# A change to a kernel

A Trainium2 kernel in raw Bass. Each change is traced through the code before it is run; then its result is given, and at the end why.

## The inputs

The reference program's inputs, by name, type and shape:

~~~text
L0_attn_x: float32 [1, 4096, 256]
L0_attn_w_in_local: float32 [768, 256]
L0_attn_b_in_local: float32 [768]
L0_attn_w_out_local: float32 [256, 256]
L0_attn_b_out_local: float32 [256]
L0_attn_w_in_global: float32 [768, 256]
L0_attn_b_in_global: float32 [768]
L0_attn_w_out_global: float32 [256, 256]
L0_attn_b_out_global: float32 [256]
L0_ffn_gate_weight: float32 [32, 256]
L0_ffn_e_score_correction_bias: float32 [32]
L0_ffn_experts_gate_up: float32 [32, 256, 256]
L0_ffn_experts_down: float32 [32, 256, 128]
L0_ffn_shared_gate_w: float32 [256, 256]
L0_ffn_shared_up_w: float32 [256, 256]
L0_ffn_shared_down_w: float32 [256, 256]
~~~

## The kernel

This version passes the check below. Parts that the changes do not touch are left out, as marked.

~~~python
from contextlib import ExitStack
import numpy as np
import concourse.bass as bass
from concourse import mybir
F32 = mybir.dt.float32
I32 = mybir.dt.int32
U32 = mybir.dt.uint32
ALU = mybir.AluOpType
ACT = mybir.ActivationFunctionType
X_AXIS = mybir.AxisListType.X
P = 128
D = 256
KC = D // P
T = 4096
NT = T // P
E = 32
I = 128
SI = 256
TOPK = 6
# ... lines 20 to 23 left out
HALF = 0.5
SEG = 64
NSEG = T // SEG
HL, HDL = 8, 32
HG, HDG = 4, 64
EPS = 1e-5
ROW = D + 2 * E
# ... lines 31 to 37 stand in the diff
    if isinstance(value, int) and value <= 0:
        return
    eng.wait_ge(sem, value)
def by_pairs(eng, n, body):
    body(0, 0)
    body(1, 1)
    with eng.Fori(1, n // 2) as pair:
        body(pair * 2, 0)
        body(pair * 2 + 1, 1)
# ... lines 47 to 60 left out
class Steps:
    def __init__(self, eng, sem):
        self.eng, self.sem, self.base, self.n = eng, sem, 0, 0
    def rebase(self, base):
        self.base, self.n = base, 0
    def did(self, ins):
        ins.then_inc(self.sem, 1)
        self.n += 1
    def sync(self):
        self.eng.wait_ge(self.sem, self.base + self.n)
    def then(self, ins):
        self.did(ins)
        self.sync()
def build(nc, x_in, gate_t, gate_bias, wgu_in, wdn_in, wsg_in, wsu_in, wsd_in,
          wi_l, bi_l, wo_l, bo_l, wi_g, bi_g, wo_g, bo_g, out):
    ctx = ExitStack()
    with ctx:
        def sb(name, shape, dt=F32):
            return ctx.enter_context(nc.sbuf_tensor(name, shape, dt))
        def sem(name):
            return ctx.enter_context(nc.semaphore(name))
        rows_dram = nc.dram_tensor("dispatch_rows", [E * CAP, ROW], F32).ap()
        answers_dram = nc.dram_tensor("answers", [T * TOPK, D], F32).ap()
        xnt_dram = nc.dram_tensor("normed_transposed", [NT, P, D], F32).ap()
        wgu = sb("wgu", [P, KC, E * 2 * I])
        wdn = sb("wdn", [P, E * D])
# ... lines 87 to 97 left out
        ident = sb("ident", [P, P])
        ones = sb("ones", [P, P])
        before = sb("before", [P, P])
# ... lines 101 to 103 left out
        iota_e = sb("iota_e", [P, E])
        iota_cap = sb("iota_cap", [P, E])
        iota_thr = sb("iota_thr", [P, E])
        iota_blk = sb("iota_blk", [P, 2])
# ... lines 108 to 127 left out
        mrep = sb("mrep", [P, 2, E + 8 - TOPK])
        slotm = sb("slotm", [P, 2, E])
        nth = sb("nth", [P, 2, E])
        sel = sb("sel", [P, 3, E])
        cw = sb("cw", [P, 2, E])
        csum = sb("csum", [P, 3, 2])
# ... lines 134 to 141 stand in the diff
        rows = blk
        xbt = sb("xbt", [P, 2, D])
        sg = sb("sg", [P, 2, I])
        hb = sb("hb", [P, 2, I])
# ... lines 146 to 171 left out
        diag_twice = flat[:, E * E:E * E + 2 * P].rearrange("p (h b) -> p h b", h=2)
        skip = flat[:, E * E + 2 * P:E * E + 4 * P]
        more_rows = flat[:, E * E + 4 * P:E * E + 4 * P + 4 * ROW].rearrange("p (q r) -> p q r", q=4)
        more_answers = flat[:, 0:4 * D].rearrange("p (q d) -> p q d", q=4)
        def block_rows(q):
            return blk[:, q, :] if q < 4 else more_rows[:, q - 4, :]
        def block_answers(q):
# ... lines 179 to 184 stand in the diff
            v = flat[:, at[0]:at[0] + n]
            at[0] += n
            if len(shape) == 2:
# ... lines 188 to 190 left out
        kt = sb("kt", [P, 2, 2 * P])[:]
        qt = [t[:].rearrange("p j s -> p (j s)").rearrange("p (m n) -> p m n", m=2) for t in (hsh, ssg)]
        ssub = share(HL, SEG)
# ... lines 194 to 209 left out
        vv = sb("vv", [P, 2, D])
# ... lines 211 to 213 left out
        prob = sb("prob", [P, HL, SEG])
# ... lines 215 to 223 left out
        ps = ctx.enter_context(nc.psum_tensor("ps", [P, 8, 512], F32))
# ... lines 225 to 230 left out
        consts = sem("consts")
        vstep = sem("vector_step")
        vpassed = sem("vector_passed")
# ... lines 234 to 239 stand in the diff
                self.xn = s("rt_xn")
                self.xt = s("rt_xt")
                self.xts = s("rt_xts")
                self.store = [s("rt_store0"), s("rt_store1")]
                self.lg = s("rt_lg")
                self.ex = s("rt_ex")
                self.sel = s("rt_sel")
                self.rk = s("rt_rk")
# ... lines 248 to 254 stand in the diff
                    self.sh_sg = s("sh_sg")
                    self.sh_h = s("sh_h")
                    self.sh_d = s("sh_d")
# ... lines 258 to 263 stand in the diff
                s = lambda name: sem(f"{name}_{n}")
                self.cnt = s("tb_diag")
# ... lines 266 to 272 stand in the diff
                self.staged = s("ex_staged")
                self.gu = s("ex_gu")
                self.sg = s("ex_sg")
# ... lines 276 to 282 stand in the diff
                s = lambda name: sem(f"{name}_{n}")
                self.ans = [[s(f"cb_ans{part}_{j}") for j in range(2)] for part in range(2)]
                self.early = s("cb_early")
                self.xs = [s(f"cb_xs{q}") for q in range(2)]
                self.gu = s("cb_gu")
# ... lines 288 to 303 left out
        X = [ExpertSems(n) for n in range(2)]
# ... lines 305 to 359 left out
        def load_experts(sp, p):
# ... lines 361 to 363 left out
            for k in range(2):
                sp.dma_start(rows_dram[bass.ds(p * (2 * CAP) + k * CAP, P), :], padt[:]).then_inc(padded, 16)
            sp.dma_start(wdn[:, bass.ds(p * (2 * D), 2 * D)], wdn_in[:, bass.ds(p * (2 * D), 2 * D)]
                         ).then_inc(ld_exp, 16)
            for c in range(KC):
                part = bass.ds(p * (4 * I), 4 * I)
                sp.dma_start(wgu[:, c, part], wgu_in[c][:, part]).then_inc(ld_exp, 16)
        def sp_route(sp, s, more=None):
# ... lines 372 to 382 left out
            with sp.Fori(1, NT // 2) as p:
                pair(p)
        def sp_experts(sp, r, s):
            sp.wait_ge(s.tab, 1)
            for q in range(4):
# ... lines 388 to 404 stand in the diff
                sp.wait_ge(x.scat[q], 16 * (NB // ANSWERS))
            for i in range(NT):
                j = i % 3
# ... lines 408 to 421 left out
        def sp_combine(sp, x, s):
# ... lines 423 to 434 left out
            for q in range(ANSWERS):
                sp.wait_ge(x.scat[q], 16 * (NB // ANSWERS))
            for i in range(NT):
                load_answers(i)
                p = i // 2
                if i == 1:
                    sp.wait_ge(x.tx, NB)
                    sp.wait_ge(x.pick, 2 * NB)
                    load_pair(8)
                    load_pair(9)
                elif i % 2 and 9 <= p + 1 < NT // 2 - 2:
                    sp.wait_ge(s.gu, p + 1)
# ... lines 447 to 452 left out
        def make_consts(pool):
# ... lines 454 to 462 left out
            pool.affine_select(out=ident[:], in_=ones[:], compare_op=ALU.is_equal, fill=0.0, base=0,
                               pattern=[[-1, P]], channel_multiplier=1).then_inc(consts, 1)
            pool.affine_select(out=before[:], in_=ones[:], compare_op=ALU.is_gt, fill=0.0, base=0,
                               pattern=[[1, P]], channel_multiplier=-1).then_inc(consts, 1)
            for g in range(2):
                st.then(pool.memset(share_of[g * SEG:(g + 1) * SEG, g:g + 1], 1.0 / SEG))
            pool.sem_inc(consts, 1)
            def iota(dst, pattern, first, mul):
                pool.iota(dst, pattern=pattern, base=first, channel_multiplier=mul,
# ... lines 472 to 478 stand in the diff
        N_CONST = 9
        def pool_route_fours(pool, s):
            def pair(p, q0):
                pool.wait_ge(s.slots, p + 1)
                pool.wait_ge(s.rx, p + 1)
                pool.sem_inc(s.take, 1)
                for m in range(2 * TOPK):
                    if m == 4 and pair_exists(p + 2) and not (isinstance(p, int) and p == 0):
                        pool.wait_ge(s.xn, p * 2 + 6)
                        pool.sem_inc(s.take, 1)
                    if m == 8 and pair_exists(p + 1):
                        pool.wait_ge(s.sel, p + 2)
                        pool.sem_inc(s.take, 1)
# ... lines 492 to 496 left out
        def pool_route_paced(pool, s):
            def step_of(i, k):
                return ((a_s, i + 1), (a_o, i), (a_qk, i + 3), (a_out, i), (a_v, i + 2), (a_pt, i + 1))[k]
            def pair(p, q0):
                pool.wait_ge(s.slots, p + 1)
                pool.wait_ge(s.rx, p + 1)
                pool.sem_inc(s.take, 1)
                for t in range(2):
                    i = p * 2 + (6 + t)
                    for k in range(TOPK):
                        if exists(i):
                            event, value = step_of(i, k)
                            if not isinstance(value, int) or value <= NT:
                                pool.wait_ge(event, value)
                                pool.sem_inc(s.take, 1)
# ... lines 512 to 520 left out
        def pool_experts(pool, s):
            with pool.Fori(0, NB // ANSWERS) as g:
                for q in range(ANSWERS):
                    pool.wait_ge(s.y, g * ANSWERS + (q + 1))
                    pool.sem_inc(s.take, 1)
# ... lines 526 to 534 left out
        def pool_combine(pool, s):
            def body(i, j):
                for k, sums in enumerate((two_sums[j][:, 0, :], two_sums[j][:, 1, :], third_sum[j])):
                    pool.wait_ge(s.red, i * 2 + (1 if k < 2 else 2))
                    if k:
                        pool.wait_ge(s.part, i * 3 + k)
                    pool.sem_inc(ppassed, 1)
                    pool.tensor_tensor(xtile(i), xtile(i), sums, ALU.add).then_inc(s.part, 1)
# ... lines 543 to 549 left out
        def mm(out_, lhs, rhs, start=True, stop=True):
            return nc.tensor.matmul(out_, lhs, rhs, start=start, stop=stop)
        def pe_route_t(pe, s, i, q, bank=RT):
# ... lines 553 to 588 left out
        def pe_route(pe, s):
# ... lines 590 to 600 left out
            def body(p, k):
                if isinstance(p, int) and p == 0:
                    pe_route_rk(pe, s, p, VO)
                    pe_shared_gu(pe, s, 1, 1)
                    transposed(1, 1 - k)
                    for t in range(2):
                        pe_shared_dn(pe, s, t, t)
                    gate_up(1)
                    pe.wait_ge(s.rkr, 1)
                    pe_route_rk(pe, s, 1, VO)
                    return
                transposed(p + 1, 1 - k)
                if not (isinstance(p, int) and p == 1):
                    pe.wait_ge(s.rkr, p)
                    pe_route_rk(pe, s, p, VO)
                for t in range(2):
                    pe_shared_dn(pe, s, p * 2 + t, t)
                gate_up(p + 1)
# ... lines 619 to 625 left out
        def pe_table(pe, s):
            pe.wait_ge(s.cnt, 1)
            for k in range(4):
                m = mm(ps[:, 0, k * P:(k + 1) * P], ones[:], diag[:, k, :])
            for h in range(2):
                m = mm(ps[:, 1, h * P:(h + 1) * P], ones[:], diag_twice[:, h, :])
            m.then_inc(s.bc, 1)
        TX, GU, DN = 0, 2, 6
# ... lines 634 to 642 stand in the diff
                b = q % LOADS
                pe.wait_ge(s.ld[b], loaded(s, n, b))
# ... lines 645 to 653 stand in the diff
                        for c in range(KC):
                            g = mm(ps[:, GU + q % 4, half * P:(half + 1) * P],
# ... lines 656 to 670 stand in the diff
        def pe_experts_run(pe, s):
# ... lines 672 to 681 stand in the diff
                if p < 8:
                    pe.wait_ge(s.early, 16 * len(FETCHED))
                elif p < NT // 2 - 1:
                    pe.wait_ge(s.xs[p % 2], 16 * ((p - 8) // 2 + 1))
                positive(pe, s.h, p - 1)
                for k in range(4):
                    for c in range(KC):
                        m = mm(ps[:, 2 * (p % 2) + k // 2, (k % 2) * 2 * P:(k % 2 + 1) * 2 * P].rearrange(
                            "p (i t) -> p i t", i=2), wsgu[:, c, k * P:(k + 1) * P],
                            pair_rows(p)[:, :, c * P:(c + 1) * P], start=(c == 0), stop=(c == KC - 1))
                m.then_inc(s.gu, 1)
            def down(i):
                pe.wait_ge(s.h, i // 2 + 1)
                positive(pe, s.sum, i - 3)
                for c in range(SI // P):
                    at_ = c * 2 * P + (i % 2) * P
# ... lines 698 to 706 left out
        def pe_sum(pe, s):
            def body(i, q):
                j = i % 3
                four = sums_of[j][0]
                pe.wait_ge(s.ans[0][j], 16 * (i // 3 + 1))
                positive(pe, s.sum, i - 3)
                for k in range(4):
                    m = mm(ps[:, q, 0:D], ident[:], four[:, k * D:(k + 1) * D], start=(k == 0), stop=(k == 3))
                m.then_inc(s.four, 1)
# ... lines 716 to 803 left out
        def pe_qk(pe, n, half, done, k, bank=QK):
# ... lines 805 to 823 left out
        def pe_t2(pe, i, bank=T2, at_=AFTER_S):
# ... lines 825 to 830 left out
        def pe_out(pe, i):
            pe.wait_ge(a_ots, i + 1)
            positive(pe, a_x2, i)
            first = isinstance(i, int) and i < 2
# ... lines 835 to 844 left out
        def pe_mix(pe, i, j):
# ... lines 846 to 848 left out
            for g in range(2):
                for r in range(4):
                    for half, bank in enumerate((HD, VO)):
                        keys, at_ = slice(half * SEG, (half + 1) * SEG), g * P + r * HDL
# ... lines 853 to 855 left out
        def pe_attend(pe, i, j, k, between):
            def turn(place):
                if place in between:
                    between[place]()
# ... lines 860 to 901 left out
        def pe_pass_b(pe, s, last_means):
            def body(p, k):
                def first():
                    if pair_exists(p - 2):
                        pe.wait_ge(s.ex, p - 1)
                    pe_route_t(pe, s, p * 2 - 2, 2 * (1 - k))
                def ranks():
                    if pair_exists(p - 2):
                        pe.wait_ge(a_ex, min(p * 2 + 2, NT) if isinstance(p, int) else p * 2 + 2)
                        pe_route_rk(pe, s, p - 2, RK_ATTEND)
                def second():
                    pe_route_lg(pe, s, p * 2 - 2, 2 * (1 - k))
                    pe_route_t(pe, s, p * 2 - 1, 2 * (1 - k) + 1)
                def before_prob():
                    ranks()
                    if pair_exists(p - 1):
                        second()
                odd = {}
                odd["before prob"] = before_prob
                if pair_exists(p - 1):
                    odd["after v"] = first
                    odd["last"] = lambda: pe_route_lg(pe, s, p * 2 - 1, 2 * (1 - k) + 1)
                if pair_exists(p - 3):
                    pe.wait_ge(s.rkr, p - 2)
                if pair_exists(p):
                    even = {}
                    if isinstance(p, int) and p < 2:
                        even, more = beside[2 * p], beside[2 * p + 1]
                        odd = {place: (lambda a=odd.get(place), b=more.get(place): [f() for f in (a, b) if f])
                               for place in ("after scores", "after qk", "after v", "before prob", "last")}
                    pe_attend(pe, p * 2, 0, k, even)
                    pe_attend(pe, p * 2 + 1, 1, k, odd)
                else:
                    if p == NT // 2:
                        pe_mix(pe, NT - 1, 1)
                        pe_out(pe, NT - 1)
                    ranks()
                    if pair_exists(p - 1):
                        first()
                        second()
                        odd["last"]()
            beside = [{"after scores": lambda: pe_t2(pe, 3, EARLY, 0), "after qk": last_means,
                       "before prob": lambda: pe.wait_ge(g_v, 1)},
# ... lines 945 to 949 left out
        def act_route_xt(act, s, i, q, bank=RT):
            j = q % 2
            act.wait_ge(s.xt, i + 1)
# ... lines 953 to 956 left out
            act.copy(xnt[:, j, :], ps[:, bank, 0:D]).then_inc(s.xts, 1)
# ... lines 958 to 962 left out
        def act_route_rows(act, s, p, k):
# ... lines 964 to 966 left out
            act.copy(rows[:, 2 * k:2 * k + 2, 0:D], xn[:, 2 * k:2 * k + 2, :]).then_inc(s.rx, 1)
        def act_route(act, s):
# ... lines 969 to 978 left out
            def body(p, k):
                if isinstance(p, int) and p == 0:
                    act_route_rows(act, s, p, k)
                    shared(p)
                    transposed(p + 1, 1 - k)
                else:
                    shared(p)
                    transposed(p + 1, 1 - k)
                    act_route_rows(act, s, p, k)
# ... lines 988 to 990 left out
            pairs_by_two(act, body, NT // 2)
        def act_experts(act, s):
            def xt_copy(n, j):
                act.wait_ge(s.tx, n + 1)
                positive(act, s.gu, n - 1)
                act.copy(xbt[:, j, :], ps[:, TX + j, 0:D]).then_inc(s.xt, 1)
            expert = [act.alloc_register(f"staged_expert{j}_{s.n}") for j in range(2)]
            def stage(n, j):
# ... lines 999 to 1004 stand in the diff
                positive(act, s.h, n - 1)
# ... lines 1006 to 1013 stand in the diff
            for j in range(2):
                act.reg_load(expert[j], itab[0:1, j:j + 1])
            xt_copy(0, 0)
            stage(0, 0)
            xt_copy(1, 1)
            stage(1, 1)
# ... lines 1020 to 1030 stand in the diff
                positive(act, s.h, p - 1)
                act.activation(pair_ssg[p % 2], ps[:, 2 * (p % 2), :], ACT.Silu).then_inc(s.sg, 1)
        def act_exp_table(act, x):
            act.wait_ge(x.h, NB)
            act.activation(sg[:, 0, 0:1], ones[:, 0:1], ACT.Exp)
        def act_late(act):
            for t in range(2):
                act.copy(late[t][:].rearrange("s (g t) -> s g t", g=2),
                         ident[0:NSEG, 2 * t:2 * t + 2].unsqueeze(2).to_broadcast([NSEG, 2, SEG])
                         ).then_inc(late_s, 1)
        def act_seg_exp(act):
            act.wait_ge(g_v, 4)
            act.activation(seg_sub[0:NSEG, 0:HG, :], seg_sub[0:NSEG, HG:2 * HG, :], ACT.Exp,
                           scale=float(HDG) ** -0.5).then_inc(g_a, 1)
        def act_v(act, i, j):
            act.wait_ge(a_v, i + 1)
            positive(act, a_o, i - 1)
            act.copy(vv[:, j, :], ps[:, VO, V0:V0 + D]).then_inc(a_vs, 1)
        def act_qk(act, p, half, k, bank=QK):
            act.wait_ge(a_qk, p * 2 + 1 + half)
# ... lines 1051 to 1057 left out
        def act_heads(act, i):
            act.wait_ge(a_o, i + 1)
            positive(act, a_out, i)
            act.copy(ot.rearrange("p (c q) -> p c q", c=KC), ps[:, HD:VO + 1, 0:P]).then_inc(a_ots, 1)
# ... lines 1062 to 1064 left out
        def act_xt(act, i, n, bank=T2, at_=AFTER_S):
            act.wait_ge(a_xt, i + 1)
            positive(act, a_v, i - 3)
            act.copy(rows_t(n), ps[:, bank, at_:at_ + D]).then_inc(a_xts, 1)
        def act_prob(act, i):
            act.wait_ge(a_pt, i + 1)
            positive(act, a_o, i)
            act.copy(pt.rearrange("p (g r) q -> p g (r q)", g=2), ps[:, QK:QK + 2, 0:4 * SEG]).then_inc(a_pts, 1)
        def act_attend(act, i, p, j, k, between):
            def turn(place):
                if place in between:
                    between[place]()
# ... lines 1077 to 1082 left out
            for h in range(HL):
                r, c = h % 4, h // 4
                at_ = 2 * r + c
                a = act.activation(ssub[:, at_, :], ps[:, r, c * SEG:(c + 1) * SEG], ACT.Exp,
                                   bias=nmax[:, h:h + 1], scale=float(HDL) ** -0.5,
                                   accum_out=psum_[:, at_:at_ + 1])
# ... lines 1089 to 1098 left out
        def act_pass_b(act, s):
            def body(p, k):
                even, odd = {}, {}
                if isinstance(p, int) and p == 1:
                    even["first"] = lambda: act_seg_exp(act)
                if pair_exists(p - 2):
                    even["first"] = lambda: act_route_ex(act, s, p - 2)
                if pair_exists(p - 1):
                    odd["after v"] = lambda: act_route_xt(act, s, p * 2 - 2, 2 * (1 - k))
                def last():
                    if pair_exists(p - 1):
                        act_route_xt(act, s, p * 2 - 1, 2 * (1 - k) + 1)
                    if pair_exists(p - 2):
                        act_route_rows(act, s, p - 2, k)
                odd["last"] = last
                if pair_exists(p):
                    act_attend(act, p * 2, p, 0, k, even)
                    act_attend(act, p * 2 + 1, p, 1, k, odd)
                else:
                    act_route_ex(act, s, p - 2)
                    if p == NT // 2:
                        act_prob(act, NT - 1)
                        act_heads(act, NT - 1)
                        for t in range(2):
                            act_route_xt(act, s, p * 2 - 2 + t, 2 * (1 - k) + t)
                    act_route_rows(act, s, p - 2, k)
# ... lines 1125 to 1134 left out
        def inverse_root(st, var, y, a, b, steps=3):
# ... lines 1136 to 1152 left out
        def v_statistics(v, st, i, n, steps=3, at=0):
# ... lines 1154 to 1162 left out
            which = slice(at, at + n)
# ... lines 1164 to 1236 left out
        def v_pairs(v, st, body, last, steps, rest=2):
# ... lines 1238 to 1250 left out
        def v_route(v, st, s):
# ... lines 1252 to 1255 left out
            def hidden(p):
                for t in range(2):
                    v.wait_ge(s.sh_sg, p * 2 + t + 1)
                    positive(v, s.sh_d, p * 2 + t - 1)
                    v.tensor_tensor(hsh[:, t, :], ssg[:, t, :], ps[:, SHARED_GU + t, SI:2 * SI],
                                    ALU.mult).then_inc(s.sh_h, 1)
            def add_shared(p):
                for t in range(2):
                    v.wait_ge(s.sh_d, p * 2 + t + 1)
                    v.scalar_tensor_tensor(out=xtile(p * 2 + t), in0=ps[:, SHARED_DN + t, 0:D], scalar=HALF,
                                           in1=xtile(p * 2 + t), op0=ALU.mult, op1=ALU.add).then_inc(s.sh_x, 1)
            def body(p, k):
                if isinstance(p, int) and p == 0:
                    v_norm(v, s, 1, 1, 2)
                    v_route_groups(v, st, s, 0)
                    v_route_six(v, st, s, 0)
                    v_route_weights(v, st, s, 0, 0)
                    v_route_ranks(v, st, s, 0, VO)
                    v_route_slots(v, st, s, 0, 0)
                    hidden(0)
                    v.wait_ge(ld_x[1], 16)
                    statistics(2)
                    v_norm(v, s, 2, 0, 0)
                    v_route_groups(v, st, s, 1)
                    v_route_six(v, st, s, 1)
                    v_route_weights(v, st, s, 1, 1)
                    v_route_ranks(v, st, s, 1, VO)
                    v_route_slots(v, st, s, 1, 1)
                    add_shared(0)
                    return
                if isinstance(p, int) and p == 1:
                    hidden(1)
                    add_shared(1)
                    v.wait_ge(ld_x[2], 16)
                    return
                if pair_exists(p + 1):
                    v_norm(v, s, p + 1, 1 - k, 2 - 2 * k)
                v_route_groups(v, st, s, p)
                v_route_six(v, st, s, p)
                hidden(p)
                v_route_ranks(v, st, s, p, VO)
                v_route_weights(v, st, s, p, k)
                v_route_slots(v, st, s, p, k)
                add_shared(p)
                if k == 0:
                    statistics(p + 2)
            v.wait_ge(ld_x[0], 16)
            v_statistics(v, st, 0, 2)
            v_norm(v, s, 0, 0, 0)
# ... lines 1305 to 1345 stand in the diff
            start = st.base + st.n
            st.rebase(start)
            def pick(n, q):
                b = q % LOADS
                v.wait_ge(s.ld[b], loaded(s, n, b))
                positive(v, s.pick, n * 2)
                positive(v, s.y, n - 3)
                for k, (col, out_) in enumerate(((COL_W, wcol), (COL_DEST, dcol))):
                    v.scalar_tensor_tensor(
                        out=picked[:, k, :], in0=iota_e[:], scalar=etab[:, bass.ds(n, 1)],
                        in1=block_rows(b)[:, col:col + E], op0=ALU.is_equal, op1=ALU.mult,
                        accum_out=out_[:, q:q + 1]).then_inc(s.pick, 1)
            def step(n, q, m=None):
                j = q % 2
                if m is None or n < NB:
                    v.wait_ge(s.sg, n + 1)
                    positive(v, s.d, n - 1)
                    v.tensor_tensor(hb[:, j, :], ps[:, GU + q % 4, P:2 * P], sg[:, j, :], ALU.mult).then_inc(s.h, 1)
                if m is None or n >= 2:
                    at_, k = (q + 6) % 8, (q + 6) % 8 % ANSWERS
# ... lines 1366 to 1368 left out
                    st.did(v.tensor_tensor(didx[:, k:k + 1], dcol[:, at_:at_ + 1], skip[:, bass.ds(n - 2, 1)], ALU.add))
                    v.wait_ge(s.d, n - 1)
                    v.wait_ge(s.pick, n * 2 - 2)
                    v.tensor_scalar(block_answers(k), ps[:, DN + j, 0:D], wcol[:, at_:at_ + 1], None, ALU.mult).then_inc(s.y, 1)
                    st.sync()
                if m is None or n + 2 < NB:
                    pick(n + 2, (q + 2) % 8)
            pick(0, 0)
# ... lines 1377 to 1388 stand in the diff
                v.wait_ge(s.pair, i + 1)
                v.tensor_tensor(xtile(i), sums_of[i % 3][1][:, 0:D], xtile(i), ALU.add).then_inc(s.own, 1)
            def stats_of(i):
# ... lines 1392 to 1394 left out
                st.did(v.bn_stats(stats[:], xtile(i)))
# ... lines 1396 to 1399 left out
            def roots(g, turn):
# ... lines 1401 to 1405 left out
                else:
                    newton(st, rstd4[:], a, b, 1)
                    if turn == 3:
# ... lines 1409 to 1413 left out
                        v.scalar_tensor_tensor(out=minus_mean[:, four, :], in0=share_rstd[:, four, :], scalar=-1.0,
                                               in1=mv[:, four, 0:1].to_broadcast([P, 4, 2]),
                                               op0=ALU.mult, op1=ALU.mult).then_inc(m_w, 1)
            def final(i, q):
                v.wait_ge(s.own, i + 1)
                v.wait_ge(s.four, i + 1)
                v.tensor_tensor(xtile(i), ps[:, q, 0:D], xtile(i), ALU.add).then_inc(s.sum, 1)
            def body(g, q):
                i = g * 4 + q
                done, turn = (g - 1, q - 1) if q else (g - 2, 3)
                if exists(i):
                    if exists(i - 2):
                        stats_of(i - 2)
                    own(i)
                    if i in (12, 14):
                        v_xn2(v, (i - 12) // 2)
                    if exists(i - 2):
                        finish_stats((q + 2) % 4)
                    if exists(i - 1):
                        final(i - 1, (q + 3) % 4)
                elif i == NT:
                    v_xn2(v, 2)
                    stats_of(NT - 2)
                    finish_stats(2)
                if 0 <= done < NT // 4:
                    roots(done, turn)
                if i == NT:
                    final(NT - 1, 3)
                    v_xn2(v, 3)
                    stats_of(NT - 1)
                    finish_stats(3)
# ... lines 1445 to 1538 left out
        def v_attend(v, st, i, between):
            def turn(place):
                if place in between:
                    between[place]()
# ... lines 1543 to 1560 left out
        def v_pass_b(v, st, s, last_roots):
            def body(p, k):
                even, odd = {}, {}
# ... lines 1564 to 1619 left out
        def _(sp):
# ... lines 1621 to 1633 left out
        def _(pool):
# ... lines 1635 to 1642 left out
        def _(pe):
# ... lines 1644 to 1656 left out
        def _(act):
# ... lines 1658 to 1667 left out
        def _(v):
# ... lines 1669 to 1709 left out
~~~

## The check

Each version is built for the chip and then run in the instruction-level simulator with its race detector on. The run must end, and the outputs must be finite and agree with the reference within bounds. A version can fail by a data race, a semaphore race, a deadlock, NaN or inf, wrong values, a read of memory that it has not written, or a refusal by the build. The simulator fills memory that was never written with NaN and refuses most reads of bytes that still belong to an earlier tile.

## Change 1, to the kernel above

~~~diff
--- before.py
+++ after.py
@@ -31,7 +31,9 @@
 COL_W, COL_DEST = D, D + E
 CAP = P + T
 NOWHERE = 2 * T * TOPK
-NB = 224
+WHOLE = T * TOPK // P
+MIXED = E // 2
+NB = WHOLE + MIXED
 MAGIC = 0x5F3759DF
 FILLER, CHOSEN = -3.0e38, 3.0e38
 def positive(eng, sem, value):
@@ -134,8 +136,10 @@
         slot = sb("slot", [P, 2, E])
         base = sb("base", [P, E])
         idx = sb("idx", [P, 4, 8], I32)
-        tbl = sb("tbl", [P, 6, E])
-        tcol = sb("tcol", [P, 12])
+        tbl = sb("tbl", [P, 8, E])
+        tcol = sb("tcol", [P, 16])
+        lent = sb("lent", [P, E])
+        half_of = sb("half_of", [P, 3])
         etab = sb("etab", [P, 2 * P])
         itab = sb("itab", [1, 4 * P], I32)
         blk = sb("blk", [P, 4, ROW])
@@ -179,6 +183,10 @@
             return yb[:, q, :] if q < 4 else more_answers[:, q - 4, :]
         staged = flat[:, E * E + 4 * P:E * E + 4 * P + 2 * KC * 2 * I].rearrange(
             "p (j c i) -> p j c i", j=2, c=KC)
+        def turned_hidden(j):
+            return kt[:, j, 0:P]
+        def upper_down(k):
+            return vv[:, k, :] if k < 2 else prob[:].rearrange("p h k -> p (h k)")[:, (k - 2) * D:(k - 1) * D]
         at = [0]
         def share(*shape):
             n = int(np.prod(shape))
@@ -234,6 +242,7 @@
         ppassed = sem("pool_passed")
         pstep = sem("pool_step")
         block = ctx.enter_context(nc.Block())
+        taken = sem("pool_taken")
         class RouteSems:
             def __init__(self, n):
                 s = lambda name: sem(f"{name}_{n}")
@@ -248,7 +257,7 @@
                 self.rkr = s("rt_rkr")
                 self.rx = s("rt_rx")
                 self.slots = s("rt_slots")
-                self.take = s("rt_take")
+                self.take = taken
                 self.scat = [s(f"rt_scat{q}") for q in range(4)]
                 if n == 0:
                     self.sh_gu = s("sh_gu")
@@ -258,6 +267,7 @@
                     self.sh_x = s("sh_x")
         LOADS, ANSWERS = 4, 8
         row_loads = [sem(f"ex_ld{q}") for q in range(LOADS)]
+        down_loads = [sem(f"ex_dn{q}") for q in range(4)]
         class ExpertSems:
             def __init__(self, n):
                 self.n = n
@@ -266,7 +276,11 @@
                 self.bc = s("tb_bc")
                 self.tab = s("tb_tab")
                 self.ld = row_loads
-                self.loaded_by_now = n * 16 * (NB // LOADS)
+                self.loaded_by_now = n * 16 * (WHOLE + 2 * MIXED) // LOADS
+                self.dn = down_loads
+                self.downs_by_now = n * 16 * MIXED // 4
+                self.th = s("ex_th")
+                self.ht = s("ex_ht")
                 self.tx = s("ex_tx")
                 self.xt = s("ex_xt")
                 self.pick = s("ex_pick")
@@ -276,7 +290,7 @@
                 self.h = s("ex_h")
                 self.d = s("ex_d")
                 self.y = s("ex_y")
-                self.take = s("ex_take")
+                self.take = taken
                 self.scat = [s(f"ex_scat{q}") for q in range(ANSWERS)]
         class CombineSems:
             def __init__(self, n):
@@ -388,17 +402,54 @@
                 sp.wait_ge(r.scat[q], 16 * TOPK * (NT // 4))
             sp.wait_ge(padded, 16 * E)
             sp.wait_ge(ld_small, N_SMALL)
-            def body(g, peeled):
+            first = [sp.alloc_register(f"first{k}_{s.n}") for k in range(2)]
+            ahead = [sp.alloc_register(f"first_half{k}_{s.n}") for k in range(16)]
+            def fetch(reg, n):
+                sp.reg_load(reg, itab[0:1, bass.ds(n + 2 * P, 1)])
+            def row_of(reg):
+                return sp.snap(reg, min_val=0, max_val=E * CAP - P)
+            def freed(n):
+                positive(sp, s.tx, n - (LOADS - 1))
+                positive(sp, s.pick, n * 2 - (2 * LOADS - 2))
+            def load(n, q, m=None):
+                at_ = row_of(first[q % 2])
+                if m is None or n + 1 < WHOLE:
+                    fetch(first[1 - q % 2], n + 1)
+                freed(n)
+                sp.dma_start(block_rows(q), rows_dram[bass.ds(at_, P), :]).then_inc(s.ld[q], 16)
+            def load_mixed(m):
+                n = WHOLE + m
+                freed(n)
+                for k in range(2):
+                    reg = ahead[(2 * m + k) % 16]
+                    sp.dma_start(block_rows(n % LOADS)[k * SEG:(k + 1) * SEG, :],
+                                 rows_dram[bass.ds(row_of(reg), SEG), :]).then_inc(s.ld[n % LOADS], 16)
+                    if m + 8 < MIXED:
+                        fetch(reg, WHOLE + 2 * (m + 8) + k)
+            upper = sp.alloc_register(f"upper_{s.n}")
+            def load_down(m):
+                n = WHOLE + m
+                sp.reg_load(upper, itab[0:1, bass.ds(WHOLE + 2 * m + 1, 1)])
+                if m >= 4:
+                    sp.wait_ge(s.d, n - 3)
+                e = sp.snap(upper, min_val=0, max_val=E - 1)
+                sp.dma_start(upper_down(n % 4), wdn_in[:, bass.ds(e * D, D)]).then_inc(s.dn[n % 4], 16)
+            fetch(first[0], 0)
+            for n in range(LOADS):
+                load(n, n, m=0)
+            with sp.Fori(1, WHOLE // LOADS - 4) as g:
                 for q in range(LOADS):
-                    n = g * LOADS + q
-                    first = sp.value_load(itab[0:1, bass.ds(n + 2 * P, 1)], min_val=0, max_val=E * CAP - P)
-                    if not peeled:
-                        sp.wait_ge(s.tx, n - (LOADS - 1))
-                        sp.wait_ge(s.pick, n * 2 - (2 * LOADS - 2))
-                    sp.dma_start(block_rows(q), rows_dram[bass.ds(first, P), :]).then_inc(s.ld[q], 16)
-            body(0, True)
-            with sp.Fori(1, NB // LOADS) as g:
-                body(g, False)
+                    load(g * LOADS + q, q)
+            for k, n in enumerate(range(WHOLE - 4 * LOADS, WHOLE)):
+                load(n, n % LOADS, m=0)
+                fetch(ahead[k], WHOLE + k)
+            for m in range(4):
+                load_down(m)
+            for m in range(MIXED + 4):
+                if m < MIXED:
+                    load_mixed(m)
+                if m >= 8:
+                    load_down(m - 4)
         def sp_sum(sp, x, s):
             ans_v = answers_dram.rearrange("(n p k) d -> n p (k d)", p=P, k=TOPK)
             for q in range(ANSWERS):
@@ -472,7 +523,7 @@
                           allow_small_or_imprecise_dtypes=True).then_inc(consts, 1)
             iota(iota_e[:], [[1, E]], 0, 0)
             iota(iota_cap[:], [[CAP, E]], P, 0)
-            iota(iota_thr[:], [[P, E]], 0, 0)
+            iota(iota_thr[:], [[P, E]], SEG, 0)
             iota(iota_blk[:], [[P, 2]], 0, 1)
             iota(tok6[:], [[TOPK * P, NT]], -1, TOPK)
             iota(magic[:], [[0, 1]], MAGIC, 0)
@@ -634,9 +685,12 @@
         def loaded(s, n, b):
             per = 16 // LOADS
             first = s.loaded_by_now
+            if isinstance(n, int) and n >= WHOLE:
+                return first + 16 * (WHOLE // LOADS) + 32 * ((n - WHOLE) // LOADS + 1)
             return first + 16 * (n // LOADS + 1) if isinstance(n, int) else n * per + (first + 16 - per * b)
         def pe_experts(pe, s):
             expert = [pe.alloc_register(f"expert{j}_{s.n}") for j in range(2)]
+            lower = [pe.alloc_register(f"lower_expert{j}_{s.n}") for j in range(3)]
             pe.wait_ge(s.tab, 1)
             pe.wait_ge(ld_exp, 16 * 3 * (NT // 2))
             def tx(n, q):
@@ -645,9 +699,36 @@
                 for c in range(KC):
                     m = pe.transpose(ps[:, TX + q % 2, c * P:(c + 1) * P], block_rows(b)[:, c * P:(c + 1) * P], ident[:])
                 m.then_inc(s.tx, 1)
+            def mixed_gate_up(n):
+                j = n % 2
+                e = pe.snap(lower[n % 3], min_val=0, max_val=E - 1)
+                pe.wait_ge(s.staged, n + 1)
+                pe.wait_ge(s.xt, n + 1)
+                for c in range(KC):
+                    for half, weights in enumerate((wgu[:, c, bass.ds(e * (2 * I), 2 * I)], staged[:, j, c, :])):
+                        g = mm(ps[half * SEG:(half + 1) * SEG, GU + n % 4, 0:2 * I],
+                               xbt[:, j, c * P + half * SEG:c * P + (half + 1) * SEG],
+                               weights, start=(c == 0), stop=(c == KC - 1))
+                g.then_inc(s.gu, 1)
+            def mixed_turn(n):
+                pe.wait_ge(s.h, n + 1)
+                pe.transpose(ps[:, GU + n % 4, D:D + P], hb[:, n % 2, :], ident[:]).then_inc(s.th, 1)
+            def mixed_down(n):
+                e = pe.snap(lower[n % 3], min_val=0, max_val=E - 1)
+                pe.wait_ge(s.ht, n - WHOLE + 1)
+                pe.wait_ge(s.dn[n % 4], s.downs_by_now + 16 * ((n - WHOLE) // 4 + 1))
+                pe.wait_ge(s.y, n - 1)
+                for half, weights in enumerate((wdn[:, bass.ds(e * D, D)], upper_down(n % 4))):
+                    g = mm(ps[half * SEG:(half + 1) * SEG, DN + n % 2, 0:D],
+                           turned_hidden(n % 2)[:, half * SEG:(half + 1) * SEG], weights)
+                g.then_inc(s.d, 1)
+            def mixed_expert(n):
+                pe.reg_load(lower[n % 3], itab[0:1, bass.ds(WHOLE + 2 * (n - WHOLE), 1)])
             def step(n, q, m=None):
                 j = q % 2
-                if m is None or n < NB:
+                if m is not None and WHOLE <= n < NB:
+                    mixed_gate_up(n)
+                elif m is None or n < WHOLE:
                     pe.wait_ge(s.staged, n + 1)
                     pe.wait_ge(s.xt, n + 1)
                     for half in range(2):
@@ -656,15 +737,21 @@
                                    staged[:, j, c, half * I:(half + 1) * I],
                                    xbt[:, j, c * P:(c + 1) * P], start=(c == 0), stop=(c == KC - 1))
                     g.then_inc(s.gu, 1)
-                if m is None or n >= 2:
+                if m is not None and WHOLE <= n - 1 < NB:
+                    mixed_turn(n - 1)
+                if m is not None and n - 2 >= WHOLE:
+                    mixed_down(n - 2)
+                elif m is None or n >= 2:
                     e = pe.snap(expert[j], min_val=0, max_val=E - 1)
                     pe.wait_ge(s.h, n - 1)
                     positive(pe, s.y, n - 3)
                     mm(ps[:, DN + j, 0:D], hb[:, j, :], wdn[:, bass.ds(e * D, D)]).then_inc(s.d, 1)
                 if m is None or n + 2 < NB:
                     tx(n + 2, (q + 2) % 8)
-                if m is None or 1 <= n < NB + 1:
+                if m is None or 1 <= n < WHOLE + 1:
                     pe.reg_load(expert[1 - j], itab[0:1, bass.ds(n - 1, 1)])
+                if m is not None and WHOLE <= n + 1 < NB:
+                    mixed_expert(n + 1)
             tx(0, 0)
             tx(1, 1)
             return step
@@ -672,10 +759,10 @@
             step = pe_experts(pe, s)
             for n in range(8):
                 step(n, n, m=0)
-            with pe.Fori(1, NB // 8 - 1) as g:
+            with pe.Fori(1, WHOLE // 8 - 1) as g:
                 for q in range(8):
                     step(g * 8 + q, q)
-            for n in range(NB - 8, NB + 2):
+            for n in range(WHOLE - 8, NB + 2):
                 step(n, n % 8, m=0)
         def pe_combine(pe, s):
             def gate_up(p):
@@ -999,6 +1086,9 @@
                 e = act.snap(expert[j], min_val=0, max_val=E - 1)
                 positive(act, s.gu, n - 1)
                 act.copy(staged[:, j, :, :], wgu[:, :, bass.ds(e * (2 * I), 2 * I)]).then_inc(s.staged, 1)
+            def turn(n):
+                act.wait_ge(s.th, n - WHOLE + 1)
+                act.copy(turned_hidden(n % 2), ps[:, GU + n % 4, D:D + P]).then_inc(s.ht, 1)
             def step(n, q, m=None):
                 j = q % 2
                 act.wait_ge(s.gu, n + 1)
@@ -1006,8 +1096,13 @@
                 act.activation(sg[:, j, :], ps[:, GU + q, 0:P], ACT.Silu).then_inc(s.sg, 1)
                 if m is None or n + 2 < NB:
                     stage(n + 2, j)
+                if m is not None and WHOLE <= n - 1:
+                    turn(n - 1)
+                if m is None or n + 2 < NB:
                     xt_copy(n + 2, j)
-                if m is None or n + 3 < NB:
+                if m is not None and WHOLE <= n + 3 < NB:
+                    act.reg_load(expert[1 - j], itab[0:1, bass.ds(2 * (n + 3) - WHOLE + 1, 1)])
+                elif m is None or n + 3 < NB:
                     act.reg_load(expert[1 - j], itab[0:1, bass.ds(n + 3, 1)])
             act.wait_ge(s.tab, 1)
             act.wait_ge(ld_exp, 16 * 3 * (NT // 2))
@@ -1020,11 +1115,12 @@
             act.reg_load(expert[0], itab[0:1, 2:3])
             for n in range(4):
                 step(n, n, m=0)
-            with act.Fori(1, NB // 4 - 1) as g:
+            with act.Fori(1, WHOLE // 4 - 1) as g:
                 for q in range(4):
                     step(g * 4 + q, q)
-            for n in range(NB - 4, NB):
+            for n in range(WHOLE - 4, NB):
                 step(n, n % 4, m=0)
+            turn(NB - 1)
         def act_combine(act, s):
             for p in range(NT // 2):
                 act.wait_ge(s.gu, p + 1)
@@ -1305,41 +1401,87 @@
             v_statistics(v, st, 2, 2, at=2)
             v.wait_ge(ld_gate, 32)
             v_pairs(v, st, body, NT // 2, 2 * ROUTE_STEPS + 20)
+        def halves_of_partitions(v, st):
+            odd, upper, nth_ = (tcol[:, k:k + 1] for k in range(3))
+            st.did(v.tensor_reduce(odd, ident[:, SEG:].rearrange("p (m k) -> p k m", k=2)[:, 1, :], X_AXIS, ALU.add))
+            st.did(v.tensor_reduce(upper, ident[:, SEG:], X_AXIS, ALU.add))
+            st.then(v.tensor_scalar(nth_, iota_blk[:, 0:1], -float(SEG), None, ALU.add))
+            st.did(v.tensor_scalar(half_of[:, 2:3], odd, float(SEG), None, ALU.mult))
+            st.then(v.tensor_scalar(half_of[:, 0:1], upper, float(CAP), -float(CAP), ALU.mult, ALU.add))
+            st.did(v.tensor_tensor(half_of[:, 0:1], half_of[:, 0:1], nth_, ALU.add))
+            st.then(v.scalar_tensor_tensor(out=nth_, in0=nth_, scalar=upper, in1=odd, op0=ALU.mult, op1=ALU.add))
+            st.then(v.scalar_tensor_tensor(out=half_of[:, 1:2], in0=nth_, scalar=-HALF, in1=iota_blk[:, 1:2],
+                                           op0=ALU.mult, op1=ALU.add))
         def v_table(v, st, r, s):
+            if s is X[0]:
+                halves_of_partitions(v, st)
             cnt, nb, cum = tbl[:, 0, :], tbl[:, 1, :], tbl[:, 2, :]
+            over, which = tbl[:, 5, :], tbl[:, 6, :]
             st.then(v.tensor_tensor(cnt, base[:], iota_cap[:], ALU.subtract))
             st.then(v.tensor_tensor(cmp_[:], cnt.unsqueeze(2).to_broadcast([P, E, E]),
                                     iota_thr[:].unsqueeze(1).to_broadcast([P, E, E]), ALU.is_gt))
             st.then(v.tensor_reduce(nb, cmp_[:], X_AXIS, ALU.add))
-            st.then(v.tensor_tensor_scan(cum, ones[:, 0:E], nb, 0.0, ALU.mult, ALU.add))
+            st.did(v.tensor_tensor_scan(cum, ones[:, 0:E], nb, 0.0, ALU.mult, ALU.add))
+            st.then(v.scalar_tensor_tensor(out=lent[:], in0=nb, scalar=-float(P), in1=cnt, op0=ALU.mult, op1=ALU.add))
+            st.then(v.tensor_scalar(lent[:], lent[:], 0.0, None, ALU.is_gt))
+            st.then(v.tensor_tensor_scan(over, ones[:, 0:E], lent[:], 0.0, ALU.mult, ALU.add))
+            mixed, left, at_, whole, off = (tcol[:, 8 + k:9 + k] for k in range(5))
+            st.then(v.tensor_scalar(left, cum[:, E - 1:E], -float(WHOLE), 0.0, ALU.add, ALU.max))
+            st.then(v.scalar_tensor_tensor(out=left, in0=left, scalar=-2.0, in1=half_of[:, 0:1], op0=ALU.mult, op1=ALU.add))
+            st.did(v.tensor_scalar(mixed, left, 0.0, None, ALU.is_ge))
+            st.then(v.tensor_tensor(over, over, cum, ALU.subtract))
+            st.then(v.scalar_tensor_tensor(out=which, in0=over, scalar=mixed, in1=cum, op0=ALU.mult, op1=ALU.add))
+            st.then(v.tensor_tensor(at_, left, half_of[:, 1:2], ALU.subtract))
+            st.then(v.scalar_tensor_tensor(out=at_, in0=at_, scalar=mixed, in1=half_of[:, 1:2],
+                                           op0=ALU.mult, op1=ALU.add))
+            st.then(v.tensor_tensor(off, half_of[:, 2:3], mixed, ALU.mult))
             for h in range(2):
                 ge, start = tbl[:, 3, :], tbl[:, 4, :]
-                ecol, scol, fcol = (tcol[:, 3 * h + k:3 * h + k + 1] for k in range(3))
-                lcol = tcol[:, 8 + h:9 + h]
-                st.then(v.tensor_scalar(ge, cum, iota_blk[:, h:h + 1], None, ALU.is_le))
+                ecol, scol, fcol = (tcol[:, k:k + 1] for k in range(3))
+                lcol, tcol_ = tcol[:, 3:4], tcol[:, 4:5]
+                place, ends = (iota_blk[:, 0:1], cum) if h == 0 else (at_, which)
+                st.then(v.tensor_scalar(ge, ends, place, None, ALU.is_le))
                 st.did(v.tensor_reduce(ecol, ge, X_AXIS, ALU.add))
-                st.then(v.tensor_tensor(start, ge, cum, ALU.mult))
+                st.then(v.tensor_tensor(start, ge, ends, ALU.mult))
                 st.then(v.tensor_reduce(scol, start, X_AXIS, ALU.max))
-                st.then(v.tensor_tensor(fcol, iota_blk[:, h:h + 1], scol, ALU.subtract))
+                st.then(v.tensor_tensor(fcol, place, scol, ALU.subtract))
+                if h:
+                    st.then(v.scalar_tensor_tensor(out=start, in0=iota_e[:], scalar=ecol, in1=nb,
+                                                   op0=ALU.is_equal, op1=ALU.mult, accum_out=whole))
+                    st.then(v.scalar_tensor_tensor(out=fcol, in0=whole, scalar=mixed, in1=fcol,
+                                                   op0=ALU.mult, op1=ALU.add))
                 st.then(v.tensor_scalar(fcol, fcol, float(P), None, ALU.mult))
-                st.then(v.tensor_scalar(tcol[:, 6 + h:7 + h], ecol, float(CAP), None, ALU.mult))
-                st.then(v.tensor_tensor(fcol, fcol, tcol[:, 6 + h:7 + h], ALU.add))
+                st.then(v.tensor_scalar(tcol_, ecol, float(CAP), None, ALU.mult))
+                st.then(v.tensor_tensor(fcol, fcol, tcol_, ALU.add))
                 st.then(v.scalar_tensor_tensor(out=start, in0=iota_e[:], scalar=ecol, in1=base[:],
                                                op0=ALU.is_equal, op1=ALU.mult, accum_out=lcol))
                 st.then(v.tensor_scalar(lcol, lcol, -2.0 * P, None, ALU.add))
-                st.did(v.tensor_tensor(tcol[:, 10 + h:11 + h], fcol, lcol, ALU.subtract))
+                if h:
+                    st.then(v.scalar_tensor_tensor(out=lcol, in0=mixed, scalar=float(SEG), in1=lcol,
+                                                   op0=ALU.mult, op1=ALU.add))
+                st.then(v.tensor_tensor(tcol_, fcol, lcol, ALU.subtract))
+                if h:
+                    st.then(v.tensor_tensor(tcol_, tcol_, off, ALU.add))
                 st.then(v.tensor_tensor(fcol, fcol, lcol, ALU.min))
-                st.then(v.tensor_scalar(fcol, fcol, float(P), None, ALU.add))
-                st.then(v.tensor_scalar(fcol, fcol, 0.0, None, ALU.max))
+                st.then(v.tensor_scalar(fcol, fcol, float(P), 0.0, ALU.add, ALU.max))
+                if h:
+                    st.then(v.tensor_tensor(fcol, fcol, half_of[:, 2:3], ALU.add))
+                    st.then(v.tensor_tensor(fcol, fcol, off, ALU.subtract))
                 st.then(v.tensor_scalar(ecol, ecol, float(E - 1), None, ALU.min))
                 st.did(v.tensor_scalar(diag[:, h, :], ident[:], ecol, None, ALU.mult))
                 st.did(v.tensor_scalar(diag[:, 2 + h, :], ident[:], fcol, None, ALU.mult))
-                st.then(v.tensor_scalar(diag_twice[:, h, :], ident[:], tcol[:, 10 + h:11 + h], None, ALU.mult))
+                st.then(v.tensor_scalar(diag_twice[:, h, :], ident[:], tcol_, None, ALU.mult))
             v.sem_inc(s.cnt, 1)
             v.wait_ge(s.bc, 1)
-            st.did(v.tensor_copy(etab[:], ps[:, 0, 0:2 * P]))
-            st.did(v.tensor_scalar(skip, ps[:, 1, 0:2 * P], iota_blk[:, 0:1], float(NOWHERE),
+            st.did(v.tensor_copy(etab[:, 0:WHOLE], ps[:, 0, 0:WHOLE]))
+            st.did(v.tensor_scalar(skip[:, 0:WHOLE], ps[:, 1, 0:WHOLE], iota_blk[:, 0:1], float(NOWHERE),
                                    ALU.is_gt, ALU.mult))
+            for k in range(2):
+                rows_ = slice(k * SEG, (k + 1) * SEG)
+                of_half = lambda bank: ps[rows_, bank, WHOLE:NB + MIXED].rearrange("p (m k) -> p m k", k=2)[:, :, k]
+                st.did(v.tensor_copy(etab[rows_, WHOLE:NB], of_half(0)))
+                st.did(v.tensor_scalar(skip[rows_, WHOLE:NB], of_half(1), iota_blk[rows_, 0:1], float(NOWHERE),
+                                       ALU.is_gt, ALU.mult))
             st.then(v.tensor_copy(itab[:], ps[0:1, 0, :]))
             v.sem_inc(s.tab, 1)
         def v_experts(v, st, s):
@@ -1377,12 +1519,12 @@
             pick(1, 1)
             for n in range(16):
                 step(n, n % 8, m=0)
-            with v.Fori(2, NB // 8 - 1) as g:
+            with v.Fori(2, WHOLE // 8 - 1) as g:
                 for q in range(8):
                     st.rebase(g * 8 + (start + q - 2))
                     step(g * 8 + q, q)
-            st.rebase(start + NB - 8 - 2)
-            for n in range(NB - 8, NB + 2):
+            st.rebase(start + WHOLE - 8 - 2)
+            for n in range(WHOLE - 8, NB + 2):
                 step(n, n % 8, m=0)
         def v_sum(v, st, s):
             def own(i):
~~~

### Trace

1. Inventory, in diff order.
 - NB becomes WHOLE + MIXED = 192 + 16 = 208.
 - `tbl` and `tcol` grow; `lent` and `half_of` are new.
 - `turned_hidden` views `kt`; `upper_down` views `vv` and `prob`.
 - The four `take` semaphores become one, `taken`.
 - `down_loads`, `th` and `ht` are added, and load counts change.
 - SP gets registers, half-block loads and down-weight loads.
 - `iota_thr` starts at 64.
 - PE gains `mixed_gate_up`, `mixed_turn`, `mixed_down`; ACT gains `turn`.
 - `v_table` builds the new table, and the loops end at WHOLE.

2. Can 208 blocks hold every row? `nb` counts thresholds 64 + 128j below cnt, so a remainder of 1..64 gives `lent` = 1 and a larger one rounds up. The counts sum to 24576 = 192*128. With W whole blocks and L lent experts, 128(W-192) = sum of gaps - sum of remainders <= 63(32-L) - L. Hence 2(W-192) + L <= 32, exactly the 32 halves.

3. `halves_of_partitions`, for partition 64+j: `upper` = 1 and `odd` = j%2. `half_of[0]` = j, `half_of[1]` = 192 + j - (j+odd)/2 = 192 + j//2, and `half_of[2]` = 64*odd. A lower partition gets `half_of[0]` = p-64-CAP, so `mixed` = 0, and `half_of[1]` = 128+p. The op that rewrites `nth_` follows one that only reads it; the read `did` is collected by the same `then`. The dependent reads all follow syncs.

4. Are the half addresses right? A lent half has `which` = `over`, and `place - scol` = 0, so `fcol` becomes 128*nb + e*CAP. `lcol` is e*CAP + cnt - 64. For cnt = 128nb + r the start is e*CAP + cnt + 64, 64 rows before the end at e*CAP + 128 + cnt. `tcol_` = 64-r, plus 64 for the odd half, matching `iota_blk[rows_, 0:1]`. An excess whole block uses `lcol` with -128, and `half_of[2]` moves its second half by 64. An unused half has ecol 32, start 0 after the max, and a `skip` above every partition. For cnt < 64 the rows reach back only into e*CAP+64 and up, which `padt` wrote. These addresses hold.

5. Columns: `of_half` takes 192+2m+k from 192:224, filling 16 columns of `etab` and `skip`. PE loads lower at 192+2m. ACT loads 2(n+3)-192+1, which at n=189 is 193, the upper half of block 192. SP fetches 256+192+2m+k. All agree.

6. Load counts. Row slots get 48*16 = 768 and 4*32 = 128, total 896 = 16*(192+32)//4. `loaded` for n=192 gives first+768+32, so both half DMAs are required. The Trainium skill's DMA page warns that two DMAs sharing a semaphore make an intermediate value meaningless; here the wait is for both together, and `freed(n)` holds the next pair until the slot's readers are done. Down slots receive 4*16 = 64, matching `downs_by_now`.

7. SP order. The peeled loads are 0..3, the loop is g=1..43 (n=4..175), then 176..191. The sixteen tail trips fill `ahead[0..15]`; `load_mixed(0)` uses 0 and 1 and refills them for halves 16 and 17. `load_down(4)` waits d >= 193, meaning block 192 has left slot 0.
 Can SP block PE? At m=8, `load_mixed(8)` waits tx 197 (PE step 194), and `load_down(4)` waits on the down of block 192, also PE step 194. That step needs down slot 0 (loaded early) and rows 196 (from m=4). At m=19, `load_down(15)` waits d >= 204, which needs block 203, loaded already. No cycle forms.

8. PE, ACT and VectorE at n=194. PE gates 194, turns 193 after h >= 194, then takes down(192), needing `ht` 1 and y >= 193-2+... ; corrected: `mixed_down(192)` waits y >= 191, so block 190 has left DN bank 6. ACT `turn(192)` runs in ACT step 193, before its `xt_copy(195)`, and needs only th(192), from PE step 193. VectorE step 193 needs d >= 192 for hb, from PE step 193's whole down(191). The end is closed too: `turn(207)` after the ACT loop serves down(207) at PE step 209.

9. Are slots overwritten while in use? `turned_hidden(n%2)` was read by down(n-2), issued before transpose n on PE, whose `th` gates the copy; matmuls complete in program order. From n = 196 on, GU bank n%4 was last read for block n-4 by `turn(n-4)`, before the `xt` that gate n waits on. The transpose uses columns 256:384 after silu and the multiply are finished, as h implies. Three `lower` registers last from step n-1 to step n+2; the refill of the same one follows the down.

10. PSUM accumulation: c is outer and half inner, so both halves have open groups in one bank. The Trainium skill's PSUM page limits a first matmul's clear to bank and written quadrants. Rows 0-63 and 64-127 are different quadrants, so the groups are independent. Output is 64 tokens by 256, from `xbt` [128,64] and weights [128,256]; the upper weights sit in `staged`. The down operands are [128,64] by [128,256].

11. Transition: step 192 still takes down(190) with the expert loaded in step 191, and loads 191's at its end because 192 < WHOLE+1. Step 193 uses it. VectorE's loop is g=2..22, and its rebase at 184 is start+182, matching one step per block from n=2. `pool_experts` runs 26 groups of eight.

12. `taken`: the printed uses are increments by the Pool queue only. A wait on it would matter, but none is printed.

13. Borrowed buffers. `kt`, `vv` and `prob` are attention storage, and the first four down loads carry no wait of their own beyond SP's entry waits. Attention precedes the second route's table; the `tab` and scatter waits cover it. Whether the combine's early fetches use those buffers is in left-out lines, as is the full count of semaphores and registers. Memory growth is under 1 KiB.

14. Forecast: no printed line fails. The riskiest new access is the DMA into `upper_down`, closed by `sp.wait_ge(s.d, n - 3)` for reuse. Residual doubt lies in hidden aliases and limits.

Verdict before the run: it passes the check (chance of passing: 76 in 100).

### Result

The version passed the check. It also gave the right result on a Trainium2 chip.

## Why change 1 passed

A near version failed with a semaphore race:

~~~text
SemaphoreRace: DVE (I-10414) waits for semaphore $114 ex_ld0 >= 784, which can be met by SP (I-472) (incremented it to 784) and also by SP (I-480) (incremented it to 800): on hardware the wait may pass after either.
~~~

From that version to this one:

~~~diff
--- before.py
+++ after.py
@@ -713,5 +713,5 @@
             def mixed_turn(n):
                 pe.wait_ge(s.h, n + 1)
-                pe.transpose(ps[:, TX + n % 2, D:D + P], hb[:, n % 2, :], ident[:]).then_inc(s.th, 1)
+                pe.transpose(ps[:, GU + n % 4, D:D + P], hb[:, n % 2, :], ident[:]).then_inc(s.th, 1)
             def mixed_down(n):
                 e = pe.snap(lower[n % 3], min_val=0, max_val=E - 1)
@@ -1089,5 +1089,5 @@
             def turn(n):
                 act.wait_ge(s.th, n - WHOLE + 1)
-                act.copy(turned_hidden(n % 2), ps[:, TX + n % 2, D:D + P]).then_inc(s.ht, 1)
+                act.copy(turned_hidden(n % 2), ps[:, GU + n % 4, D:D + P]).then_inc(s.ht, 1)
             def step(n, q, m=None):
                 j = q % 2
@@ -1520,10 +1520,10 @@
             for n in range(16):
                 step(n, n % 8, m=0)
-            with v.Fori(2, NB // 8 - 1) as g:
+            with v.Fori(2, WHOLE // 8 - 1) as g:
                 for q in range(8):
                     st.rebase(g * 8 + (start + q - 2))
                     step(g * 8 + q, q)
-            st.rebase(start + NB - 8 - 2)
-            for n in range(NB - 8, NB + 2):
+            st.rebase(start + WHOLE - 8 - 2)
+            for n in range(WHOLE - 8, NB + 2):
                 step(n, n % 8, m=0)
         def v_sum(v, st, s):
~~~

Each mixed block loads its row slot with two 64-row DMAs, each adding 16 to the same semaphore. The slot is ready only after both. Block 192 is the first: slot 0 stands at 48*16 = 768 after the whole blocks, then 784, then 800.

`loaded` asks for `first + 16 * (WHOLE // LOADS) + 32 * (...)` = 800 only for a Python integer. For a loop register it returns `n * per + (first + 16 - per * b)` = 192*4 + 16 = 784.

What keeps this right is `with v.Fori(2, WHOLE // 8 - 1) as g:`. It ends at n = 183, so its last `pick` is for block 185. The unrolled `range(WHOLE - 8, NB + 2)` then picks block 192 from step 190 with an integer.

The near version looped to `NB // 8 - 1`, that is g = 2..24 and n = 16..199. `pick(192)` inside it waited for 784. The message shows this: DVE waits `ex_ld0 >= 784`, met by SP's increment to 784 and also by the one to 800. The rule comes from the message. The Trainium skill's DMA page agrees that an intermediate value does not tell which bytes have landed.

The near version also put the hidden transpose in `TX + n % 2`; the message does not concern that, and its effect alone is not run.

The trace in hindsight. Step 6 decided most of it: it found 768+32 for block 192 and that both half DMAs are required. It did not mention that this branch of `loaded` serves integers only. Step 11 gave the VectorE loop as g=2..22 but tied it to the `st` rebase, not to the load count, so the join of the two was left unmade. Step 9 closed the GU bank for the transpose with the right waits. Steps 12 and 13 leaned on left-out lines: waits on `taken`, the order of attention and experts, later users of `kt`, `vv` and `prob`, and the full semaphore and register counts. The simulator pass settles these for this build; the correct chip result is a separate observation.

To carry over. When some blocks of a pipelined loop begin to take two DMAs on one semaphore, check for every engine that waits on it that the register loop, its look-ahead included, ends before the first such block, because a linear count formula would wait for only one of the two.
